# A change to a kernel

A Trainium2 kernel in raw Bass. Each change is traced through the code before it is run; then its result is given, and at the end why.

## The inputs

From the reference program:

~~~python
kernel_name = 'mk_seq_postln_d4_jaxref_r8_6464d3'
~~~

The reference program's inputs, by name, type and shape:

~~~text
L0_attn_x: float32 [1, 1024, 256]
L0_attn_w_project: float32 [768, 256]
L0_attn_w_out: float32 [256, 256]
L0_ffn_w_gate: int8 [256, 1024]
L0_ffn_w_up: int8 [256, 1024]
L0_ffn_w_down: int8 [1024, 256]
L0_ffn_s_gate: float32 [1024]
L0_ffn_s_up: float32 [1024]
L0_ffn_s_down: float32 [256]
L1_attn_Wq: float32 [256, 256]
L1_attn_Wk: float32 [256, 64]
L1_attn_Wv: float32 [256, 64]
L1_attn_Wo: float32 [256, 256]
L1_attn_lam: float32 [16]
L1_ffn_gate_weight: float32 [8, 256]
L1_ffn_gate_w: float32 [8, 176, 256]
L1_ffn_up_w: float32 [8, 176, 256]
L1_ffn_down_w: float32 [8, 256, 176]
L1_ffn_sh_gate_w: float32 [352, 256]
L1_ffn_sh_up_w: float32 [352, 256]
L1_ffn_sh_down_w: float32 [256, 352]
L2_attn_w_qkv: float32 [256, 768]
L2_attn_w_out: float32 [256, 256]
L2_ffn_weight: float32 [256, 256]
L2_ffn_bias: float32 [256]
L3_attn_Wq: float32 [256, 256]
L3_attn_Wk: float32 [256, 256]
L3_attn_Wv: float32 [256, 256]
L3_attn_Wo: float32 [256, 256]
L3_ffn_W_up: float32 [1024, 256]
L3_ffn_W_gate: float32 [1024, 256]
L3_ffn_W_down: float32 [256, 1024]
~~~

## The kernel

This version passes the check below. Parts that the changes do not touch are left out, as marked.

~~~python
from contextlib import ExitStack
import numpy as np
import concourse.bass as bass
from concourse import mybir
F32 = mybir.dt.float32
BF16 = mybir.dt.bfloat16
F32R = mybir.dt.float32r
I32 = mybir.dt.int32
I8 = mybir.dt.int8
ALU = mybir.AluOpType
ACT = mybir.ActivationFunctionType
AX = mybir.AxisListType
TOP_BITS = 12
TOP = -(1 << (24 - TOP_BITS))
P = 128
S = 1024
D = 256
NT = S // P
ND = D // P
HALF = 512
TH = HALF // P
NH, HD = 16, 16
HG = 4
NG = NH // HG
STRIP = 32
ROWS = 64
DUP = ROWS // HD
TWO = P // ROWS
Q_HIGH, K_HIGH = (1, 0, 1, 0), (1, 1, 0, 0)
RING = 3
Q_PARTS = (0, 0, 1, 0, 2, 1, 1, 2)
K_PARTS = (0, 1, 0, 2, 0, 1, 2, 1)
SUB = HD // 2
NEG = -1.0e30
LOWEST = -3.0e38
EPS = 1e-5
ONES_PAIR = float(np.array([0x3F803F80], np.uint32).view(np.float32)[0])
KV = 4
WIN = 64
EW = 5
UW = 8
EXPERTS, F_EXP, F_SH = 8, 176, 352
F_MOE = EXPERTS * F_EXP + F_SH
NF_MOE = -(-F_MOE // P)
F = 1024
NF = F // P
NEXP1 = EXPERTS + 1
C_ID, C_TRI, C_MASK = 0, 128, 256
C_WMASK = 768
C_LOW8, C_LOW4, C_CNT, C_FLOOR, C_LAM = 1536, 1600, 1616, 1624, 1632
C_SG, C_SU, C_GW = 1648, 1656, 1664
C_ALL = 1680
# ... lines 53 to 68 left out
def row_selectors():
    r = np.arange(P)[:, None]
    j, copy, d = (x[None, :] for x in np.unravel_index(np.arange(P), (TWO, DUP, HD)))
    own = r % STRIP == j * HD + d
    parts = [own & (np.array(high)[copy] == k) for high in (Q_HIGH, K_HIGH) for k in (1, 0)]
    parts += [np.broadcast_to(r % ROWS // 2 == i, (P, P)) for i in range(TWO)]
    return np.stack(parts, 1).astype(np.float32)
def windowed_selectors():
    r = np.arange(P)[:, None]
    u, group, d = (x[None, :] for x in np.unravel_index(np.arange(P), (2, len(Q_PARTS), SUB)))
    one = [(r % STRIP == x * HD + u * SUB + d) & (np.array(parts)[group] == k)
           for parts in (Q_PARTS, K_PARTS) for k in range(3) for x in range(TWO)]
    bits = np.where(np.stack(one, 1), 0x3F80, 0).astype(np.uint16)
    return np.ascontiguousarray(bits.reshape(P, -1)).view(np.int32)
def expert_selector():
    f = np.arange(NF_MOE * P)
    owner = np.where(f < EXPERTS * F_EXP, f // F_EXP, EXPERTS)
    one = (owner[None, :] == np.arange(NEXP1)[:, None]) & (f < F_MOE)[None, :]
    return np.tile(one, (3, 1)).astype(np.float32)
def rope_tables():
    inv = (1.0 / 10000.0 ** (np.arange(0, HD, 2, dtype=np.float32) / np.float32(HD))).astype(np.float32)
    f = np.arange(S, dtype=np.float32)[None, :] * np.concatenate([inv, inv])[:, None]
    sign = np.where(np.arange(HD) < HD // 2, -1.0, 1.0)[:, None].astype(np.float32)
    t = np.stack([np.cos(f), np.sin(f) * sign], 1).astype(np.float32)
    return np.ascontiguousarray(np.tile(t, (P // HD, 1, 1)))
ATT, WATT, GLU, MOE, BIN, TERN = range(6)
SUBLAYERS = (ATT, GLU, WATT, MOE, ATT, BIN, ATT, TERN)
LAST_ATT = 6
LEAD = 2
E_EXP = NG * 12 * 2
W_E = ND + 6 + 2 * ND
E_USES = {ATT: 8 + 4 * NG + TH + E_EXP + 2 * NG + 8, WATT: W_E, GLU: 2 * NF + 4, MOE: 2 * NF_MOE + 4, BIN: 4, TERN: 2 * NF + 4}
def e_before(s):
    return sum(E_USES[k] for k in SUBLAYERS[:s]) - (ND if s else 0)
def e_chunk(s, i):
    return e_before(s) + i + 1 + (ND if s and i >= LEAD else 0)
OUT_FIRST = {ATT: 1, GLU: 1, WATT: 0, MOE: 0, BIN: 1, TERN: 1}
def halves_out(s):
    first = OUT_FIRST[SUBLAYERS[s]]
    return first, 1 - first
def halves_in(s):
    return halves_out(s - 1) if s else (0, 1)
STAGES = [(0, 0), (0, 1), (1, 1), (2, 1), (3, 1), (3, 0), (2, 0), (1, 0)]
MIXED = [s for s in STAGES if s[1] != STAGES[-1][1]][-1]
STEPS = [(g, qh, kb) for g, qh in STAGES for kb in range(TH * (qh + 1))]
STEP = {step: n for n, step in enumerate(STEPS)}
def span(qh, kb):
    q0 = max(qh * HALF, kb * P)
    return q0, (qh + 1) * HALF - q0
def operands(first, second):
    def build(kind, side, g, half):
        return kind, side, g, half
    early = [build("b", side, 0, first) for side in "qk"] + [build("s", side, 0, first) for side in "qk"] \
        + [build("s", "q", 1, first), ("x1",)] + [build("b", side, 0, second) for side in "qk"] \
        + [build("s", side, 0, second) for side in "qk"] + [build("s", "k", 1, first)]
    late = [("v", k) for k in range(TH)] + [build("s", side, 1, second) for side in "qk"]
    for pair in ((0, 1), (1, 1)):
        late += [build("b", side, 1, pair[0]) for side in "qk"]
        late += [build("s", side, g, pair[0]) for g in (2, 3) for side in "qk"]
    return early + late
LEAN = 600
class Clock:
    SEEN, FREED, SWITCH, TURN = 230, 90, 95, 4 * 112 + 100
    def __init__(self):
        self.pe = self.act = self.pool = 0
        self.dve = 6500
        self.e, self.r = [0, 0], [0, 0, 0]
    def tensor(self, start, cost):
        self.pe = max(self.pe, start) + cost
    def scalar(self, cost):
        self.act = max(self.act, self.pe + self.SEEN) + cost
        self.e = [self.e[1], self.act + self.FREED]
        return self.act + self.FREED
    def vector(self, cost):
        self.dve = max(self.dve, self.pe + self.SEEN) + cost
        self.r = self.r[1:] + [self.dve + self.FREED]
        return self.dve + self.FREED
def attention_plan(s):
    clock, plan, done, bases = Clock(), [], {}, []
    first, second = halves_in(s)
    build = operands(first, second)
    units = [[("max", g, t, c, i) for t in range(qh * TH, (qh + 1) * TH) for c in range(1 + qh) for i in range(TWO)]
             + [("m", g, qh)] for g, qh in STAGES]
    units = [u for stage in units for u in stage]
    exps = [("exp",) + step + (i,) for step in STEPS for i in range(TWO)]
# ... lines 154 to 157 left out
    def columns(item):
        if item[0] == "max":
            return min((item[2] + 1) * P - item[3] * HALF, HALF)
        return span(item[2], item[3])[1]
# ... lines 162 to 223 left out
    def wanted(item):
        n = STAGES.index((item[1], item[2] // TH))
        need = [("s", side, item[1], half) for side in "qk" for half in range(item[2] // TH + 1)]
        return need + ([("mT",) + STAGES[n - 2]] if n >= 2 else [])
    def ready(item):
        kind = item[0]
# ... lines 230 to 232 left out
        if kind == "m":
            n = STAGES.index(item[1:])
            return done[("mT",) + STAGES[n - 2]] if n >= 2 else 0
        if kind == "mT":
            n = STAGES.index(item[1:])
# ... lines 238 to 262 left out
        if kind == "b":
            if len(bases) >= RING:
                old = bases[-RING]
                if any(("s", old[1], g, old[3]) not in done for g in (2 * old[2], 2 * old[2] + 1)):
                    return None
            return max(clock.e[0], done.get(("x1",), 0) if item[3] == second else 0)
        if kind == "s":
            return max(clock.e[0], done[("b", item[1], item[2] // 2, item[3])])
# ... lines 271 to 294 left out
    if s == 4:
        at = plan.index(("accT",) + STAGES[-3])
        plan[at:at] = [("weights", n) for n in range(6)]
    return plan
W_SOON, W_LATE = halves_in(SUBLAYERS.index(WATT))
W_OUT, W_END = halves_out(SUBLAYERS.index(WATT))
W_FIRST = TH * W_OUT
W_HALVES = [(2, W_SOON), (2, W_LATE)] + [(tile, half) for half in (W_OUT, W_END) for tile in range(2)]
T_ORDER = [TH * half + k for half in (W_OUT, W_END) for k in range(TH)]
UNITS = [(t, g) for t in T_ORDER for g in range(NG)]
def windowed_plan():
    def rows(side, g, half):
        return [("s", side, g, x, half) for x in range(TWO)]
    before = [("R", 0, 0), ("R", 0, 1), ("v", W_SOON), ("x1",)] + [("R", i, k) for i in (1, 2, 3) for k in range(2)] \
# ... lines 309 to 336 left out
PLANS = {s: attention_plan(s) for s, kind in enumerate(SUBLAYERS) if kind == ATT}
W_BEFORE, W_PLAN = windowed_plan()
W_RING = [item for item in W_PLAN if item[0] in ("S", "s")]
def w_banks(item):
    return 2 * (W_RING.index(item) + 1)
def w_tile(item):
    _, side, g, x, half = item
    return W_HALVES.index((2 if side == "k" else g // 2, half))
R_ATT = sum({"max": 2, "accT": 1, "proj": 1}.get(item[0], 0) for item in PLANS[0]) + TH
E_OF = {"b": 1, "v": 1, "s": 1, "mT": 1, "exp": 1, "x1": ND, "outT": ND, "new": ND}
BASES = {s: [item for item in plan if item[0] == "b"] for s, plan in PLANS.items()}
DIAGS = [(g, qh, kb, i) for g, qh in STAGES for kb in range(qh * TH, (qh + 1) * TH) for i in range(2)]
E_BY = {s: {item: sum(E_OF.get(x[0], 0) for x in plan[:n + 1]) for n, item in enumerate(plan)}
        for s, plan in PLANS.items()}
def e_after(s, item):
    plan = PLANS[s]
    return e_before(s) + E_BY[s][item] - (0 if s else ND * (plan.index(item) >= plan.index(("x1",))))
R_GLU = 2 * NF + NT
def uses_of_r(gi):
    n = R_ATT + R_GLU
    for item in W_BEFORE + W_PLAN:
        n += {"R": 1, "v": 1, "uT": 1, "accT": 1, "outT": ND, "proj": 1}.get(item[0], 0)
        if item == ("uT", gi):
            return n
def build(nc, t_in, out):
    with ExitStack() as ctx:
        def sb(name, shape, dt=F32):
            return ctx.enter_context(nc.sbuf_tensor(name, shape, dt))
        def sem(name):
            return ctx.enter_context(nc.semaphore(name))
        with nc.sbuf_tensor("QO", [P, NH * S], BF16) as QO, \
                nc.sbuf_tensor("KO", [P, NH * S], BF16) as KO, \
                nc.sbuf_tensor("PB", [P, 2 * HG * HALF], F32) as PB, \
                nc.sbuf_tensor("parts", [P, 2, 3, S], BF16) as parts, \
                nc.sbuf_tensor("WF", [P, 2 * ND * F_MOE], F32) as WF:
# ... lines 372 to 376 left out
        X = sb("X", [P, NT, D])
        xT = sb("xT", [P, ND, S])
        V = sb("V", [P, NT * NH, STRIP])
        rest = sb("rest", [P, 2, HALF])
        A = sb("A", [P, NT, D])
        acc = sb("acc", [P, 2, HALF])
        WA = [sb(f"WA{i}", [P, ND * 4 * D]) for i in range(2)]
        WB = sb("WB", [P, ND, D])
        biasB = sb("biasB", [P, D])
        sdown = sb("sdown", [P, D])
        cst = sb("cst", [P, C_ALL])
        idb = sb("idb", [P, P], BF16)
        wmaskb = sb("wmaskb", [P, 2, P], BF16)
        ones = sb("ones", [P, P])
        sel_r = sb("sel_r", [P, 3 * TWO, P], F32R)
        ms = sb("ms", [P, 2, HALF], F32R)
        y_f = sb("y_f", [P, 2, HALF])
        junk = sb("junk", [P, 3, HALF], BF16)
        nms_r = sb("nms_r", [P, 2, TH, P], F32R)
        pmx = sb("pmx", [P, 2, 3, NT, HG])
        nm = sb("nm", [P, 2, NT, HG])
        em = sb("em", [P, 2, NT, HG])
        rc = sb("rc", [P, 2, HALF // STRIP])
        stats = sb("stats", [P, NT, 6])
        mv = sb("mv", [P, NT, 2])
        lnv = sb("lnv", [P, 4, TH])
        wm = sb("wm", [P, 6, NT, EXPERTS])
        wmx = sb("wmx", [P, NT, NEXP1])
        wp = sb("wp", [P, NT, 3, NEXP1], BF16)
        tern = sb("tern", [P, 24])
        r12 = sb("r12", [P, NT, NH, 2])
        nm2 = sb("nm2", [P, 4, HG])
        cc = sb("cc", [P, 4, 2, HG])
        q_op = QO[:, :].rearrange("p (h n) -> p h n", h=NH)
        qd, kd = (t[:, :].rearrange("p (g n) -> p g n", g=NH // TWO) for t in (QO_r, KO_r))
        base = parts_r[:, :].rearrange("p (r k n) -> p r k n", r=RING, k=2)
        tri = cst[:, C_MASK:C_MASK + HALF]
        kw_op = KO[:, 0:KV * (WIN + S)].rearrange("p (h n) -> p h n", h=KV)
        q_two = QO[:, :].rearrange("p (g i x n) -> p g x i n", g=NG, i=TWO, x=TWO)
        k_two = KO[:, 0:KV * (WIN + S)].rearrange("p (i x n) -> p x i n", i=TWO, x=TWO)
        sel_w = junk[:, :, :].rearrange("p b n -> p (b n)").rearrange("p (s k x c) -> p s k x c", s=2, k=3, x=TWO)
        piece = parts[:, :, :, :].rearrange("p b k n -> p (b k n)").rearrange("p (i k n) -> p i k n", i=4, k=3)
        hid = [t[:, :].bitcast(F32)[:, 0:NF_MOE * HALF].rearrange("p (f n) -> p f n", f=NF_MOE) for t in (QO, KO)]
# ... lines 420 to 450 left out
        def w_att(s, lo, n):
            w = {0: 0, 2: 1, 4: 0, 6: 1}[s]
            width = 4 * D if s != 2 else 960
            v = WA[w][:, 0:ND * width].rearrange("p (c n) -> p c n", c=ND)
            return v[:, :, lo:lo + n]
        bank = [ctx.enter_context(nc.psum_tensor(f"bank{i}", [P, HALF], F32)) for i in range(3)]
        pair = [ctx.enter_context(nc.psum_tensor(f"pair{i}", [P, 2, HALF], F32)) for i in range(2)]
        pvb = ctx.enter_context(nc.psum_tensor("pvb", [P, HALF], F32))
        r_full, r_free = sem("r_full"), sem("r_free")
        e_full, e_free = sem("e_full"), sem("e_free")
        dve_step = sem("dve_step")
# ... lines 462 to 473 left out
        mp_ready = sem("mp_ready")
# ... lines 475 to 478 left out
        em_ready = sem("em_ready")
# ... lines 480 to 500 left out
        def a_of(s):
            return {0: 0, 4: 1, 6: 2}[s]
# ... lines 503 to 506 left out
        def _(sp):
            def load(dst, src, s):
                sp.dma_start(dst, src).then_inc(s, 16)
# ... lines 510 to 518 left out
            load(WA[1][:, 0:ND * 960], t_in["w_watt"], ld_watt)
            load(WB[:, :, :], t_in["bin_w"], ld_bin)
            load(biasB[:, :], t_in["bin_b"].partition_broadcast(P), ld_bin)
            for s in range(len(SUBLAYERS)):
# ... lines 523 to 531 left out
                if s == 4:
                    sp.wait_ge(mp_ready, len(STAGES) + 2)
                    load(WF[:, 0:2 * ND * F + NF * D], t_in["tern_w"], ld_tern)
                if SUBLAYERS[s] == WATT:
# ... lines 536 to 554 left out
        def _(pool):
            steps = 0
            def step(ins):
                nonlocal steps
                steps += 1
                ins.then_inc(pool_step, 1)
                pool.wait_ge(pool_step, steps)
            def blank_v(n):
                step(pool.memset(V[:, :, :], 0.0))
                pool.memset(V[:, :, HD:HD + 1], 1.0).then_inc(v_blank, 1)
                pool.wait_ge(v_blank, n)
            def last_bits(s):
                for i in range(2 * NF):
                    n = 2 * NF * int(s > 1) + i
                    pool.wait_ge(h_first, n + 1)
                    pool.tensor_tensor(hid_k[i // NF][:, 1, i % NF, :], rest[:, i % 2, :], acc[:, i % 2, :], ALU.subtract)\
                        .then_inc(h_last, 1)
            def causal_half(s, item):
                _, g, qh, kb, i = item
                pool.wait_ge(e_free, e_after(s, item))
                p2 = pb[:, STEP[g, qh, kb] % 2, 2 * i:2 * i + 2, 0:P]
                pool.affine_select(p2, p2, pattern=[[0, 2], [1, P]], compare_op=ALU.is_ge, fill=0.0, base=0,
                                   channel_multiplier=-1).then_inc(causal, 1)
            def low_part(s, n, item):
                pool.wait_ge(e_free, e_after(s, item))
                pool.tensor_tensor(base[:, n % RING, 1, :], y_f[:, n % 2, :], base[:, n % RING, 0, :].bitcast(F32),
                                   ALU.subtract).then_inc(low_ready, 1)
            def ternary():
                for k, w, w_r in ternary_pieces:
                    step(pool.tensor_scalar(tt[:, :], w, tern[:, 6 + k:7 + k], 1.0, ALU.is_gt, ALU.mult))
                    yield
                    step(pool.tensor_scalar(w, w, tern[:, 9 + k:10 + k], 1.0, ALU.is_lt, ALU.mult))
                    yield
                    step(pool.tensor_tensor(w_r, w, tt[:, :], ALU.subtract))
                    yield
                pool.memset(tt[:, 0:1], 0.0).then_inc(tern_ready, 1)
            def attention(s, between):
                n = len(STAGES) * a_of(s)
                for item in PLANS[s]:
                    if item[0] == "b":
                        low_part(s, n, item)
                        n += 1
                        if n == len(STAGES) + 2 and s == 4:
                            pool.wait_ge(xn_ready, NT * s)
                            blank_v(3)
# ... lines 600 to 617 left out
            def lowest(i):
                tile, half = W_HALVES[i]
                rows = P if tile < 2 else KV * HD
                pool.wait_ge(w_mid, i + 1)
                pool.tensor_tensor(piece[0:rows, i % 4, 2, :], w_buf[i % 2][0:rows, 1, :], piece[0:rows, i % 4, 1, :],
                                   ALU.subtract).then_inc(w_lo, 1)
# ... lines 624 to 651 left out
        def _(act):
            e_used = 0
            def e_slot():
                nonlocal e_used
                e_used += 1
                act.wait_ge(e_full, e_used)
                return pair[(e_used - 1) % 2]
            def copy_transposed(half):
                for c in range(ND):
                    ps = e_slot()
                    act.activation(xT[:, c, half * HALF:(half + 1) * HALF], ps[:, 0, :], ACT.Copy).then_inc(e_free, 1)
            def cast_constants():
                act.wait_ge(ld_cst, 16)
                act.activation(idb[:, :], idf, ACT.Copy).then_inc(cast_ready, 1)
                act.activation(wmaskb[:, :, :], cst[:, C_WMASK:C_WMASK + 2 * P].rearrange("p (k n) -> p k n", k=2), ACT.Copy)\
                    .then_inc(cast_ready, 1)
            def attention(s):
                scale = 1.0 / 32 if s == LAST_ATT else 0.25
                a = a_of(s)
                n_acc = ACC0[s]
                n_base = len(STAGES) * a
                if s == 0:
                    act.wait_ge(ld_pick, 16)
# ... lines 675 to 678 left out
                for item in PLANS[s]:
                    if item == ("x1",):
                        if s:
                            copy_transposed(halves_in(s)[1])
                        else:
                            cast_constants()
                    if item[0] == "b":
                        ps = e_slot()[:, 0, :]
                        if n_base >= 2:
                            act.wait_ge(low_ready, n_base - 1)
                        act.activation(y_f[:, n_base % 2, :], ps, ACT.Copy)
                        act.activation(base[:, n_base % RING, 0, :], ps, ACT.Copy).then_inc(e_free, 1)
                        n_base += 1
                    if item[0] == "s":
                        _, side, g, half = item
                        to = qd if side == "q" else kd
                        act.activation(to[:, TWO * g:TWO * g + TWO, half * HALF:(half + 1) * HALF], e_slot()[:, :, :],
                                       ACT.Copy).then_inc(e_free, 1)
                    if item[0] == "mT":
                        _, g, qh = item
                        n = len(STAGES) * a + STAGES.index((g, qh))
                        if s == LAST_ATT:
                            ts = slice(qh * TH, (qh + 1) * TH)
                            act.wait_ge(mp_ready, n + 1)
                            act.activation(em[:, n % 2, ts, :], nm[:, n % 2, ts, :], ACT.Exp, scale=scale)\
                                .then_inc(em_ready, 1)
                        act.activation(ms[:, n % 2, :], e_slot()[:, 0, :], ACT.Copy).then_inc(e_free, 1)
                    if item[0] == "exp":
                        _, g, qh, kb, i = item
                        st = STEP[g, qh, kb]
                        n = span(qh, kb)[1]
                        if s == st == i == 0:
                            act.wait_ge(glu_ready, 2)
                        if st >= 2 and i == 0:
                            act.wait_ge(pv_done, PV0[s] + st - 1)
                        ps = e_slot()
                        act.activation(pb[:, st % 2, 2 * i:2 * i + 2, 0:n], ps[:, :, 0:n], ACT.Exp, scale=scale)\
                            .then_inc(e_free, 1)
                    if item[0] == "acc":
                        _, g, qh = item
                        act.wait_ge(pv_done, PV0[s] + STEP[g, qh, TH * (qh + 1) - 1] + 1)
                        act.activation(acc[:, n_acc % 2, :], pvb[:, :], ACT.Copy).then_inc(acc_ready, 1)
                        n_acc += 1
                    if item[0] == "v":
                        _, k = item
                        act.wait_ge(v_blank, {0: 2, 4: 3, 6: 3}[s])
# ... lines 725 to 727 left out
                    if item[0] in ("outT", "new"):
                        copy_transposed(halves_out(s)[0])
                copy_transposed(halves_out(s)[1])
            def windowed(s):
                n_acc = ACC0[s]
                def highest(i):
                    rows = P if W_HALVES[i][0] < 2 else KV * HD
                    act.wait_ge(w_rows, i + 1)
                    act.activation(piece[0:rows, i % 4, 0, :], w_buf[i % 2][0:rows, 0, :], ACT.Copy).then_inc(w_hi, 1)
                def spread_to(item):
                    _, side, g, x, half = item
                    if side == "q":
                        return q_two[:, g, x, :, half * HALF:(half + 1) * HALF]
                    return k_two[:, x, :, WIN + half * HALF:WIN + (half + 1) * HALF]
                for item in W_BEFORE:
                    if item[0] == "x1":
                        copy_transposed(halves_in(s)[1])
                    if item[0] == "R" and item[2]:
                        highest(item[1])
                    if item[0] == "s":
                        act.activation(spread_to(item), e_slot()[:, :, :], ACT.Copy).then_inc(e_free, 1)
                for item in W_PLAN:
# ... lines 750 to 755 left out
                    if item[0] == "S":
# ... lines 757 to 761 left out
                        for z in range(2):
                            act.wait_ge(wmax_ready, 2 * k + z + 1)
                            for hh in range(HG):
                                last = act.activation(ew[k % EW][:, z, hh, :], slot[:, z, hh * P:(hh + 1) * P], ACT.Exp,
                                                      bias=nm2[:, (2 * k + z) % 4, hh:hh + 1],
                                                      accum_out=r12[:, t, g * HG + hh, z:z + 1])
                            last.then_inc(w_free, 1)
                    if item[0] == "acc":
                        act.wait_ge(pv_done, PV0[s] + item[1] + 1)
                        act.activation(acc[:, n_acc % 2, :], pvb[:, :], ACT.Copy).then_inc(acc_ready, 1)
                        n_acc += 1
                for half in reversed(halves_out(s)):
                    copy_transposed(half)
            def ffn(s, nf, gate_scale, n_hid=None):
                def typed(i):
                    act.wait_ge(h_first, n_hid + i + 1)
                    act.activation(hid_k[i // nf][:, 0, i % nf, :], acc[:, i % 2, :], ACT.Copy).then_inc(h_typed, 1)
                for i in range(2 * nf):
                    fc = i % nf
                    rows = P if nf == NF or fc < nf - 1 else F_MOE - P * (nf - 1)
                    ps = e_slot()
                    act.activation(sg[0:rows, i % 4, :], ps[0:rows, 0, :], ACT.Silu, scale=gate_scale(fc))\
                        .then_inc(e_free, 1)
                    if i == LEAD - 1:
                        copy_transposed(halves_in(s)[1])
                        if SUBLAYERS[s] == MOE:
                            act.wait_ge(logit_max, 1)
                            act.activation(wm[:, 1, :, :], wm[:, 0, :, :], ACT.Exp).then_inc(logit_exp, 1)
                            act.wait_ge(ld_sel, 16)
                            act.activation(selb[:, :], selF[:, :], ACT.Copy).then_inc(cast_ready, 1)
# ... lines 792 to 795 left out
                if s < len(SUBLAYERS) - 1:
                    copy_transposed(halves_out(s)[0])
            for s in range(len(SUBLAYERS)):
                kind = SUBLAYERS[s]
                if kind == ATT:
                    attention(s)
                elif kind == WATT:
                    windowed(s)
                elif kind == GLU:
                    ffn(s, NF, lambda fc: cst[:, C_SG + fc:C_SG + fc + 1], 0)
                elif kind == MOE:
                    ffn(s, NF_MOE, lambda fc: 1.0)
                elif kind == TERN:
                    ffn(s, NF, lambda fc: tern[:, 12:13], 2 * NF)
                else:
                    for half in (halves_in(s)[1], halves_out(s)[0]):
                        copy_transposed(half)
        @block.vector
        def _(dve):
            r_used = 0
            steps = 0
            def r_slot():
                nonlocal r_used
                r_used += 1
                dve.wait_ge(r_full, r_used)
                return bank[(r_used - 1) % 3]
            def r_done(ins):
                ins.then_inc(r_free, 1)
            def r_wait():
                dve.wait_ge(r_free, r_used)
            def step(ins):
                nonlocal steps
                steps += 1
                ins.then_inc(dve_step, 1)
                dve.wait_ge(dve_step, steps)
            def split(x, hi, mid, lo, tmp):
                step(dve.tensor_copy(hi, x))
                step(dve.tensor_tensor(tmp, x, hi, ALU.subtract))
                step(dve.tensor_copy(mid, tmp))
                return dve.tensor_tensor(lo, tmp, mid, ALU.subtract)
# ... lines 836 to 850 left out
            def post(s, k):
                half = halves_out(s)[k]
                for t in range(half * TH, (half + 1) * TH):
                    residual(s, t)
                normalise(s, k)
            def normalise(s, k, which=(0, 1, 2)):
                t0 = halves_out(s)[k] * TH
                v, y, w = lnv[:, 0, :], lnv[:, 1, :], lnv[:, 2, :]
                def refine():
                    step(dve.scalar_tensor_tensor(w, y, -0.5, y, ALU.mult, ALU.mult))
                    step(dve.tensor_tensor(w, w, v, ALU.mult))
                    step(dve.scalar_tensor_tensor(y, w, 1.5, y, ALU.add, ALU.mult))
                if 0 in which:
                    for t in range(t0, t0 + TH):
                        last = dve.bn_aggr(mv[:, t, :], stats[:, t, :])
                    step(last)
                    step(dve.tensor_scalar(v, mv[:, t0:t0 + TH, 1], EPS, None, ALU.add))
                    step(dve.tensor_scalar(y.bitcast(I32), v.bitcast(I32), 1, None, ALU.logical_shift_right))
                    step(dve.tensor_scalar(y.bitcast(I32), y.bitcast(I32), -1.0, float(0x5F3759DF), ALU.mult, ALU.add))
# ... lines 870 to 872 left out
                if 2 in which:
                    for t in range(t0, t0 + TH):
                        dve.tensor_scalar(X[:, t, :], X[:, t, :], mv[:, t, 0:1], lnv[:, 1, t - t0:t - t0 + 1],
                                          ALU.subtract, ALU.mult).then_inc(xn_ready, 1)
                    dve.wait_ge(xn_ready, NT * s + TH * (k + 1))
            def prepare_weights(n):
                if n == 0:
                    dve.wait_ge(ld_bin, 32)
                    dve.scalar_tensor_tensor(rest[:, :, 0:D], WB[:, :, :], -1.0, WB[:, :, :], ALU.mult, ALU.max)\
                        .then_inc(abs_ready, 1)
                    dve.wait_ge(abs_ready, 1)
                    step(dve.tensor_scalar(WB[:, :, :], WB[:, :, :], 0.0, 2.0, ALU.is_ge, ALU.mult))
                    step(dve.tensor_scalar(WB[:, :, :], WB[:, :, :], 1.0, None, ALU.subtract))
                if n == 1:
                    ps = r_slot()
                    r_done(dve.tensor_scalar(carry[:, :], ps[:, 0:D], 1.0 / D, None, ALU.mult))
                    r_wait()
                    dve.tensor_tensor(WB[:, :, :], WB[:, :, :], carry[:, :].unsqueeze(1).to_broadcast([P, ND, D]),
                                      ALU.mult).then_inc(bin_ready, 1)
                if n in (2, 3):
# ... lines 893 to 906 left out
            def down_weights():
                dve.wait_ge(ld_glu, 16 * 3)
                dve.tensor_copy(WF_r[:, 2 * ND * F:2 * ND * F + NF * D], raw[:, 2 * ND * F:2 * ND * F + NF * D])\
                    .then_inc(glu_ready, 1)
            def maximum(b, t, c, j):
                n = min((t + 1) * P - c * HALF, HALF)
                ps = r_slot()
                to = pmx[:, b, c, t, j:j + 1]
                if (t + 1) * P - c * HALF <= HALF:
                    r_done(dve.tensor_tensor_reduce(junk[:, (r_used - 1) % 3, 0:n], ps[:, 0:n], tri[:, HALF - n:HALF], 1.0, LOWEST,
                                                    ALU.add, ALU.max, accum_out=to))
                else:
                    r_done(dve.tensor_reduce(to, ps[:, 0:n], AX.X, ALU.max))
            def attention(s):
# ... lines 921 to 925 left out
                for item in PLANS[s]:
# ... lines 927 to 938 left out
                    if item[0] == "max":
# ... lines 940 to 942 left out
                        for j in range(TWO):
                            maximum(STAGES.index((g, t // TH)) % 2, t, c, TWO * i + j)
                    if item[0] == "m":
                        _, g, qh = item
                        n = STAGES.index((g, qh))
                        b = n % 2
                        ts = slice(qh * TH, (qh + 1) * TH)
                        r_wait()
                        step(dve.tensor_reduce(nm[:, b, ts, :], pmx[:, b, :, ts, :].rearrange("p c t j -> p t j c"),
                                               AX.X, ALU.max, negate=True))
                        if n >= 2:
                            dve.wait_ge(e_free, e_after(s, ("mT",) + STAGES[n - 2]))
                        rows = nms_r[:, n % 2, :, :].rearrange("p t (j x) -> p t j x", j=TWO)[:, :, :, 0:2 * TWO]\
                            .rearrange("p t j (i k) -> p t i j k", k=2)
                        top, low = rows[:, :, :, :, 0], rows[:, :, :, :, 1]
                        m = nm[:, b, ts, :].rearrange("p t (i j) -> p t i j", j=TWO)
                        step(dve.tensor_copy(top, m))
                        dve.tensor_tensor(low, m, top.bitcast(F32), ALU.subtract).then_inc(mp_ready, 1)
                        if (s, n) == (0, 0):
                            down_weights()
                    if item[0] == "accT":
                        _, g, qh = item
                        t0 = qh * TH
                        if s == LAST_ATT:
                            dve.wait_ge(em_ready, STAGES.index((g, qh)) + 1)
                        r_wait()
                        ps = r_slot()[:, :].rearrange("p (t h c) -> p t h c", t=TH, h=HG)
                        o = A[:, t0:t0 + TH, g * HG * HD:(g + 1) * HG * HD].rearrange("p t (h d) -> p t h d", d=HD)
                        den = rc[:, 0, :].rearrange("p (t h) -> p t h", h=HG)
                        inv = rc[:, 1, :].rearrange("p (t h) -> p t h", h=HG)
                        wide = inv.unsqueeze(3).to_broadcast([P, TH, HG, HD])
                        if s != LAST_ATT:
                            step(dve.reciprocal(inv, ps[:, :, :, HD]))
                            r_done(dve.tensor_tensor(o, ps[:, :, :, 0:HD], wide, ALU.mult))
                        else:
                            e = em[:, STAGES.index((g, qh)) % 2, t0:t0 + TH, :]
                            cnt = cst[:, C_CNT + t0:C_CNT + t0 + TH].unsqueeze(2).to_broadcast([P, TH, HG])
                            num = big[:, :].rearrange("p (t h d) -> p t h d", t=TH, h=HG)
                            w = wsuf[:, t0:t0 + TH, g * HG * HD:(g + 1) * HG * HD]\
                                .rearrange("p t (h d) -> p t h d", d=HD)
                            step(dve.tensor_tensor(den, e, cnt, ALU.mult))
                            step(dve.tensor_tensor(den, ps[:, :, :, HD], den, ALU.add))
                            step(dve.reciprocal(inv, den))
                            step(dve.tensor_tensor(num, w, e.unsqueeze(3).to_broadcast([P, TH, HG, HD]), ALU.mult))
                            step(dve.tensor_tensor(num, ps[:, :, :, 0:HD], num, ALU.add))
                            r_done(dve.tensor_tensor(o, num, wide, ALU.mult))
                    if item[0] == "proj":
                        residual(s, TH * halves_out(s)[0] + item[1])
                    if item[0] == "norm":
                        normalise(s, 0)
                if SUBLAYERS[s + 1] in (GLU, TERN):
                    split_x(s + 1, 0)
                post(s, 1)
            def windowed(s):
                dve.wait_ge(ld_rope, 32)
                def rotate(i, k):
                    tile, half = W_HALVES[i]
                    rows, sc = (P, SUB ** -0.5) if tile < 2 else (KV * HD, 1.0)
                    x = w_buf[i % 2]
                    if i >= 2 and k == 0:
                        dve.wait_ge(w_lo, i - 1)
                    r_done(dve.scalar_tensor_tensor(x[0:rows, k, :], r_slot()[0:rows, :], sc,
                                                    rope[0:rows, k, half * HALF:(half + 1) * HALF], ALU.mult, ALU.mult))
                    if k:
                        r_wait()
                        dve.tensor_tensor(x[0:rows, 0, :], x[0:rows, 0, :], x[0:rows, 1, :], ALU.add).then_inc(w_rows, 1)
                        turned.append(i)
                def v_tiles(half):
                    dve.wait_ge(w_blank, 1)
                    dst = v_own[:, half * TH:(half + 1) * TH, :, 0:HD]
                    r_done(dve.tensor_copy(dst, r_slot()[:, 0:TH * KV * HD].rearrange("p (t h d) -> p t h d", t=TH, h=KV)))
                    r_wait()
                    dve.nop().then_inc(v_there, 1)
                def middle(i):
                    rows = P if W_HALVES[i][0] < 2 else KV * HD
                    dve.wait_ge(w_hi, i + 1)
                    x, left = (w_buf[i % 2][0:rows, k, :] for k in range(2))
                    step(dve.tensor_tensor(left, x, piece[0:rows, i % 4, 0, :], ALU.subtract))
                    dve.tensor_copy(piece[0:rows, i % 4, 1, :], left).then_inc(w_mid, 1)
                def ratio(k):
                    t, g = UNITS[k]
                    b = k % 4
                    heads = slice(g * HG, (g + 1) * HG)
                    if k >= 4:
                        dve.wait_ge(u_ready, k - 3)
                    dve.wait_ge(w_free, w_banks(("S", k)))
                    step(dve.reciprocal(cc[:, b, 0, :], r12[:, t, heads, 1]))
                    dve.tensor_tensor(cc[:, b, 1, :], cc[:, b, 0, :], r12[:, t, heads, 0], ALU.mult).then_inc(ratio_ready, 1)
# ... lines 1031 to 1119 left out
            def copy_weights():
                ps = r_slot()
                r_done(dve.tensor_copy(wT[0:3 * NEXP1, :], ps[0:3 * NEXP1, :].bitcast(BF16)))
            def split_x(s, k):
                which = int(s > 1)
                dve.wait_ge(e_free, e_chunk(s, LEAD) - 1 if k else e_before(s) - ND)
                n = 2 * which + k
                f, fr = x_k[k]
                half = halves_in(s)[k]
                x = xT[:, :, half * HALF:(half + 1) * HALF]
                step(dve.tensor_scalar(f[:, 0].bitcast(I32), x.bitcast(I32), TOP, None, ALU.bitwise_and))
                dve.tensor_tensor(fr[:, 1], x, f[:, 0], ALU.subtract).then_inc(x_rest, 1)
                dve.wait_ge(x_rest, n + 1)
                dve.tensor_copy(fr[:, 0], f[:, 0]).then_inc(x_first, 1)
                dve.wait_ge(x_first, n + 1)
            def short_ffn(s, up_scale):
                which = int(s > 1)
                for half in range(2):
                    for fc in range(NF):
                        i = half * NF + fc
                        n = 2 * NF * which + i
                        ps = r_slot()
                        dve.wait_ge(e_free, e_chunk(s, i))
                        if i >= 2:
                            dve.wait_ge(h_last, n - 1)
                        r_done(dve.scalar_tensor_tensor(rest[:, i % 2, :], ps[:, :], up_scale(fc), sg[:, i % 4, :],
                                                        ALU.mult, ALU.mult))
                        r_wait()
                        if i >= 2:
                            dve.wait_ge(h_typed, n - 1)
                        dve.tensor_scalar(acc[:, i % 2, :].bitcast(I32), rest[:, i % 2, :].bitcast(I32),
                                          TOP, None, ALU.bitwise_and).then_inc(h_first, 1)
                        if i == 2:
                            split_x(s, 1)
                    post(s, half)
            def moe(s):
                nf = NF_MOE
                def rows(fc):
                    return P if fc < nf - 1 else F_MOE - P * (nf - 1)
                def gated(i):
                    n = rows(i % nf)
                    ps = r_slot()
                    dve.wait_ge(e_free, e_chunk(s, i))
                    r_done(dve.tensor_tensor(sgu[0:n, i % 3, :], ps[0:n, :], sg[0:n, i % 4, :], ALU.mult))
                def weighted(i):
                    n = rows(i % nf)
                    ps = r_slot()
                    r_done(dve.tensor_tensor(hid[i // nf][0:n, i % nf, :], ps[0:n, :], sgu[0:n, i % 3, :], ALU.mult))
# ... lines 1168 to 1197 left out
        def _(pe):
# ... lines 1199 to 1201 left out
            def r_slot():
                nonlocal r_used
                r_used += 1
                if r_used > 3:
                    pe.wait_ge(r_free, r_used - 3)
                return bank[(r_used - 1) % 3]
            def e_slot():
                nonlocal e_used
                e_used += 1
                if e_used > 2:
                    pe.wait_ge(e_free, e_used - 2)
                return pair[(e_used - 1) % 2]
            def x_ready(half):
                if x_at[half]:
                    pe.wait_ge(e_free, x_at[half])
            def over_width(ps, w, x):
                for c in range(ND):
                    last = pe.matmul(ps, w(c), x(c), start=(c == 0), stop=(c == ND - 1))
                return last
            def transpose_tiles(ps, src, half, c):
                for tt_ in range(TH):
                    last = pe.transpose(ps[:, tt_ * P:(tt_ + 1) * P], src[:, half * TH + tt_, c * P:(c + 1) * P], idf)
                return last
            def transpose_half(src, half):
                for c in range(ND):
                    transpose_tiles(e_slot()[:, 0, :], src, half, c).then_inc(e_full, 1)
            def new_x(s, half):
                pe.wait_ge(xn_ready, NT * s + TH * (halves_out(s).index(half) + 1))
                transpose_half(X, half)
                x_at[half] = e_used
            def project_tile(t, w):
                ps = r_slot()
                over_width(ps[:, 0:D], lambda c: xT[:, c, t * P:(t + 1) * P], lambda c: w[:, c, :]).then_inc(r_full, 1)
            def project_out(s, half, w):
                for t in range(half * TH, (half + 1) * TH):
                    project_tile(t, w)
            def last_half_out(s, w, new_first):
                half = halves_out(s)[1]
                pe.wait_ge(r_free, r_used)
                transpose_half(A, half)
                if new_first:
                    new_x(s, 1 - half)
                pe.wait_ge(e_free, e_used)
                project_out(s, half, w)
            def attention(s):
# ... lines 1247 to 1249 left out
                for item in PLANS[s]:
# ... lines 1251 to 1334 left out
                    if item[0] == "pv":
# ... lines 1336 to 1342 left out
                        if (g, qh, kb, 1) in DIAGS:
                            pe.wait_ge(causal, len(DIAGS) * a + DIAGS.index((g, qh, kb, 1)) + 1)
                        for j in range(HG):
                            last = pe.matmul(pvb[j * STRIP:(j + 1) * STRIP, q0 - qh * HALF:HALF],
# ... lines 1347 to 1370 left out
                def tile_rows(i, k):
                    tile, half = W_HALVES[i]
                    rows, at = ((P, tile * P + k * D) if tile < 2 else (KV * HD, 2 * D + k * KV * HD))
                    x_ready(half)
                    w = w_att(s, at, rows)
                    ps = r_slot()
                    over_width(ps[0:rows, :], lambda c: w[:, c, :],
                               lambda c: xT[:, c, half * HALF:(half + 1) * HALF]).then_inc(r_full, 1)
                def v_tiles(half):
                    w = w_att(s, 2 * D + 2 * KV * HD, KV * HD)
                    x_ready(half)
                    ps = r_slot()
                    for k in range(TH):
                        t = half * TH + k
                        last = over_width(ps[:, k * KV * HD:(k + 1) * KV * HD], lambda c: xT[:, c, t * P:(t + 1) * P],
                                          lambda c: w[:, c, :])
                    last.then_inc(r_full, 1)
                def spread(item, ps):
                    _, side, g, x, half = item
                    at = w_tile(item)
                    pe.wait_ge(w_lo, at + 1)
                    for k in range(3):
                        for i in range(TWO):
                            r0 = ((g % 2 * TWO if side == "q" else 0) + i) * STRIP
                            last = pe.matmul(ps[:, i, :], sel_w[r0:r0 + STRIP, ("q", "k").index(side), k, x, :],
                                             piece[r0:r0 + STRIP, at % 4, k, :], start=(k == 0), stop=(k == 2))
                            if k == 2 and i < TWO - 1:
                                yield last
                    yield last
# ... lines 1400 to 1486 left out
            def short_ffn(s):
                which = int(s > 1)
                assert e_used == e_before(s)
                pe.wait_ge(*((glu_ready, 2) if s == 1 else (tern_ready, 1)))
                def gate_up(half):
                    pe.wait_ge(x_rest, 2 * which + half + 1)
                    pe.wait_ge(x_first, 2 * which + half + 1)
                    for fc in range(NF):
                        if (half, fc) == (0, LEAD):
                            new_x(s - 1, halves_in(s)[1])
                        for side in range(2):
                            ps = e_slot()[:, 0, :] if side == 0 else r_slot()[:, :]
                            for c in range(ND):
                                for k in range(2):
                                    last = pe.matmul(ps, gu_r[:, c, side, fc * P:(fc + 1) * P], x_k[half][1][:, k, c, :],
                                                     start=(c + k == 0), stop=(c + k == 2))
                            last.then_inc((e_full, r_full)[side], 1)
                def down(half):
                    n = NF * (2 * which + half + 1)
                    pe.wait_ge(h_last, n)
                    pe.wait_ge(h_typed, n)
                    for k in range(TH):
                        ps = r_slot()
                        at = k * P
                        for fc in range(NF):
                            for part in range(2):
                                last = pe.matmul(ps[:, 0:D], hid_k[half][:, part, fc, at:at + P], wd_r[:, fc, :],
                                                 start=(fc + part == 0), stop=(fc + part == NF))
                        last.then_inc(r_full, 1)
                gate_up(0)
                down(0)
                gate_up(1)
                if s < len(SUBLAYERS) - 1:
                    new_x(s, halves_out(s)[0])
                down(1)
            def moe(s):
# ... lines 1523 to 1525 left out
                def rows(fc):
                    return P if fc < nf - 1 else F_MOE - P * (nf - 1)
                def project(ps, side, i):
                    k, fc = divmod(i, nf)
                    half = halves_in(s)[k]
                    n = rows(fc)
                    return over_width(ps[0:n, :], lambda c: gu_moe[:, c, side, fc * P:fc * P + n],
                                      lambda c: xT[:, c, half * HALF:(half + 1) * HALF])
                def gate(i):
                    project(e_slot()[:, 0, :], 0, i).then_inc(e_full, 1)
                def up(i):
                    project(r_slot(), 1, i).then_inc(r_full, 1)
                def weights(i):
                    k, fc = divmod(i, nf)
                    half = halves_in(s)[k]
                    n = rows(fc)
                    pe.matmul(r_slot()[0:n, :], selb[:, fc * P:fc * P + n],
                              wT[0:3 * NEXP1, half * HALF:(half + 1) * HALF], start=True, stop=True).then_inc(r_full, 1)
                def down(k):
                    pe.wait_ge(r_free, r_used)
                    for t in range(TH):
                        ps = r_slot()
                        at = t * P
                        for fc in range(nf):
                            n = rows(fc)
                            last = pe.matmul(ps[:, 0:D], hid[k][0:n, fc, at:at + P], wd_moe[0:n, fc, :],
                                             start=(fc == 0), stop=(fc == nf - 1))
                        last.then_inc(r_full, 1)
                first, second = halves_in(s)
                x_ready(first)
                for i in range(LEAD):
                    gate(i)
                    up(i)
                new_x(s - 1, second)
                ps = r_slot()
                for t in range(NT):
                    x_ready(t // TH)
                    last = over_width(ps[:, t * EXPERTS:(t + 1) * EXPERTS], lambda c: xT[:, c, t * P:(t + 1) * P],
                                      lambda c: cst[:, C_GW + c * EXPERTS:C_GW + (c + 1) * EXPERTS])
# ... lines 1565 to 1575 left out
                for i in range(LEAD + 1):
                    weights(i)
                for k, half in enumerate((first, second)):
                    x_ready(half)
                    for i in range(max(k * nf, LEAD + 1), (k + 1) * nf):
                        if i > LEAD + 1:
                            gate(i)
                        up(i)
                        weights(i)
                    if k:
                        new_x(s, first)
                    else:
                        pe.wait_ge(ld_moed, 16)
                    down(k)
            for s in range(len(SUBLAYERS)):
                kind = SUBLAYERS[s]
                if kind == ATT:
                    attention(s)
                elif kind == WATT:
                    windowed(s)
                elif kind == GLU:
                    short_ffn(s)
                elif kind == MOE:
                    moe(s)
                elif kind == TERN:
                    short_ffn(s)
                else:
                    pe.wait_ge(bin_ready, 1)
                    first, second = halves_in(s)
                    x_ready(first)
                    project_out(s, first, WB)
                    new_x(s - 1, second)
                    x_ready(second)
                    project_out(s, second, WB)
                    new_x(s, first)
def arrange(i):
    g = {k: np.asarray(v) for k, v in i.items()}
    def chunks(a):
        return np.ascontiguousarray(a.reshape(-1, P, a.shape[1]).transpose(1, 0, 2))
    x = g["L0_attn_x"].reshape(S, D)
    swap = (np.arange(HD) + HD // 2) % HD
    wq, wk = g["L1_attn_Wq"], g["L1_attn_Wk"]
    wqs = wq.reshape(D, NH, HD)[:, :, swap].reshape(D, NH * HD)
    wks = wk.reshape(D, KV, HD)[:, :, swap].reshape(D, KV * HD)
    cst = constants()
    cst[:, C_LAM:C_LAM + NH] = g["L1_attn_lam"][None, :]
    cst[:, C_SG:C_SG + NF] = g["L0_ffn_s_gate"].reshape(NF, P).T
    cst[:, C_SU:C_SU + NF] = g["L0_ffn_s_up"].reshape(NF, P).T
    cst[:, C_GW:C_GW + ND * EXPERTS] = chunks(g["L1_ffn_gate_weight"].T).reshape(P, -1)
    gate = np.concatenate([g["L1_ffn_gate_w"].reshape(-1, D), g["L1_ffn_sh_gate_w"]], 0).T
    up = np.concatenate([g["L1_ffn_up_w"].reshape(-1, D), g["L1_ffn_sh_up_w"]], 0).T
    down = np.concatenate([g["L1_ffn_down_w"].transpose(0, 2, 1).reshape(-1, D), g["L1_ffn_sh_down_w"].T,
                           np.zeros((NF_MOE * P - F_MOE, D), np.float32)], 0)
    flat = lambda a: np.ascontiguousarray(a).reshape(P, -1)
    return {
        "pick": row_selectors().reshape(P, -1),
        "x": chunks(x),
        "xT": chunks(x.T),
        "cst": cst,
        "sel": expert_selector(),
        "rope": rope_tables(),
        "sel_w": windowed_selectors(),
        "w_att0": flat(chunks(np.concatenate([g["L0_attn_w_project"].T, g["L0_attn_w_out"].T], 1))),
        "w_watt": flat(chunks(np.concatenate([wq, wqs, wk, wks, g["L1_attn_Wv"], g["L1_attn_Wo"]], 1))),
        "w_att2": flat(chunks(np.concatenate([g["L2_attn_w_qkv"], g["L2_attn_w_out"]], 1))),
        "w_att3": flat(chunks(np.concatenate([g[f"L3_attn_{k}"] for k in ("Wq", "Wk", "Wv", "Wo")], 1))),
        "glu_gu": flat(chunks(np.concatenate([g["L0_ffn_w_gate"], g["L0_ffn_w_up"]], 1))).view(np.int32),
        "glu_d": flat(chunks(g["L0_ffn_w_down"])).view(np.int32),
        "glu_sd": np.ascontiguousarray(g["L0_ffn_s_down"]),
        "moe_gu": flat(chunks(np.concatenate([gate, up], 1))),
        "moe_d": chunks(down),
        "bin_w": chunks(g["L2_ffn_weight"].T),
        "bin_b": np.ascontiguousarray(g["L2_ffn_bias"]),
        "tern_w": np.concatenate([flat(chunks(np.concatenate([g["L3_ffn_W_up"].T, g["L3_ffn_W_gate"].T], 1))),
                                  flat(chunks(g["L3_ffn_W_down"].T))], 1),
    }
def kernel(**inputs):
    import concourse.bacc as bacc
    from concourse.bass_utils import run_bass_kernel_spmd
    nc = bacc.Bacc("TRN2", target_bir_lowering=False, num_devices=1,
                   dynamic_dma_scratch_size=2048)
    arrays = arrange(inputs)
    t_in = {k: nc.dram_tensor("in_" + k, a.shape, mybir.dt.from_np(a.dtype), kind="ExternalInput").ap()
            for k, a in arrays.items()}
    out = nc.dram_tensor("out", (1, S, D), F32, kind="ExternalOutput").ap()
    build(nc, t_in, out)
    return run_bass_kernel_spmd(nc, [{"in_" + k: a for k, a in arrays.items()}], core_ids=[0]).results[0]["out"]
~~~

## The check

Each version is built for the chip and then run in the instruction-level simulator with its race detector on. The run must end, and the outputs must be finite and agree with the reference within bounds. A version can fail by a data race, a semaphore race, a deadlock, NaN or inf, wrong values, a read of memory that it has not written, or a refusal by the build. The simulator fills memory that was never written with NaN and refuses most reads of bytes that still belong to an earlier tile. The race detector takes semaphore waits and drains, with what follows from them, as order. Queue order serves between TensorE's matmuls and transposes, except in the row-tile case below; on another engine it does not order a compute instruction's write after an earlier compute instruction's read, whatever the distance. It also counts as data races, when nothing orders them, two engines on one PSUM bank and 32-partition quadrant, reads included; two matmuls from different row tiles of one tiling mode into one bank and quadrant; and two Pool instructions in which different Q7 cores both read or both write the same 16 partitions, the cores being counted from each operand's start partition. A wait on an engine's compute instruction covers its earlier compute instructions. Most reads of SBUF or PSUM bytes last written under another tensor's name are refused, padding included.

## Change 1, to the kernel above

~~~diff
--- before.py
+++ after.py
@@ -102,7 +102,7 @@
     return sum(E_USES[k] for k in SUBLAYERS[:s]) - (ND if s else 0)
 def e_chunk(s, i):
     return e_before(s) + i + 1 + (ND if s and i >= LEAD else 0)
-OUT_FIRST = {ATT: 1, GLU: 1, WATT: 0, MOE: 0, BIN: 1, TERN: 1}
+OUT_FIRST = {ATT: 1, GLU: 1, WATT: 0, MOE: 0, BIN: 0, TERN: 1}
 def halves_out(s):
     first = OUT_FIRST[SUBLAYERS[s]]
     return first, 1 - first
@@ -395,7 +395,7 @@
         nms_r = sb("nms_r", [P, 2, TH, P], F32R)
         pmx = sb("pmx", [P, 2, 3, NT, HG])
         nm = sb("nm", [P, 2, NT, HG])
-        em = sb("em", [P, 2, NT, HG])
+        em = sb("em", [P, 4, NT, HG])
         rc = sb("rc", [P, 2, HALF // STRIP])
         stats = sb("stats", [P, NT, 6])
         mv = sb("mv", [P, NT, 2])
@@ -700,7 +700,7 @@
                         if s == LAST_ATT:
                             ts = slice(qh * TH, (qh + 1) * TH)
                             act.wait_ge(mp_ready, n + 1)
-                            act.activation(em[:, n % 2, ts, :], nm[:, n % 2, ts, :], ACT.Exp, scale=scale)\
+                            act.activation(em[:, n % 4, ts, :], nm[:, n % 2, ts, :], ACT.Exp, scale=scale)\
                                 .then_inc(em_ready, 1)
                         act.activation(ms[:, n % 2, :], e_slot()[:, 0, :], ACT.Copy).then_inc(e_free, 1)
                     if item[0] == "exp":
@@ -975,7 +975,7 @@
                             step(dve.reciprocal(inv, ps[:, :, :, HD]))
                             r_done(dve.tensor_tensor(o, ps[:, :, :, 0:HD], wide, ALU.mult))
                         else:
-                            e = em[:, STAGES.index((g, qh)) % 2, t0:t0 + TH, :]
+                            e = em[:, STAGES.index((g, qh)) % 4, t0:t0 + TH, :]
                             cnt = cst[:, C_CNT + t0:C_CNT + t0 + TH].unsqueeze(2).to_broadcast([P, TH, HG])
                             num = big[:, :].rearrange("p (t h d) -> p t h d", t=TH, h=HG)
                             w = wsuf[:, t0:t0 + TH, g * HG * HD:(g + 1) * HG * HD]\
@@ -1601,13 +1601,12 @@
                     short_ffn(s)
                 else:
                     pe.wait_ge(bin_ready, 1)
-                    first, second = halves_in(s)
-                    x_ready(first)
-                    project_out(s, first, WB)
-                    new_x(s - 1, second)
-                    x_ready(second)
-                    project_out(s, second, WB)
-                    new_x(s, first)
+                    for half in halves_out(s):
+                        if half == halves_in(s)[1]:
+                            new_x(s - 1, half)
+                        x_ready(half)
+                        project_out(s, half, WB)
+                    new_x(s, halves_out(s)[0])
 def arrange(i):
     g = {k: np.asarray(v) for k, v in i.items()}
     def chunks(a):
~~~

### Trace

1. The hunks, in order.
   - `OUT_FIRST[BIN]` goes from 1 to 0. It changes `halves_out(5)`, `halves_in(6)` and hence `PLANS[6]`, plus the half indices of X and xT.
   - `em` goes from `[P, 2, NT, HG]` to `[P, 4, NT, HG]`, from 256 to 512 bytes per partition.
   - The ACT write in `mT` now indexes `em` by `n % 4`; `nm` keeps `n % 2`.
   - The DVE read in `accT` now indexes `em` by stage modulo 4.
   - The TensorE BIN branch is reordered: `halves_out(s)` drives projection, and `new_x(s - 1, half)` comes before its projection. It touches `e_full`, `r_full`, `xn_ready`, `pair` and `bank`.

2. Halves. `SUBLAYERS` has ATT at 4, BIN at 5, ATT at 6. `halves_out(4)` is (1, 0), so `halves_in(5)` is still (1, 0). `halves_out(5)` was (1, 0) and is now (0, 1). `halves_in(6)` becomes (0, 1), while `halves_out(6)` and TERN's input stay (1, 0).

3. TensorE BIN by hand. For half 0, `half == halves_in(s)[1]` is 0 == 0, so `new_x(4, 0)` runs, then `x_ready(0)` and `project_out(5, 0, WB)`. For half 1 the test is false, so `x_ready(1)` and `project_out(5, 1, WB)` follow. Last comes `new_x(5, 0)`. Two `new_x` calls give four E uses, and `E_USES[BIN]` is 4. Counts after BIN are unchanged.

4. Can `new_x(4, 0)` at the start block for ever? It waits `xn_ready >= 32 + 4 * 2 = 40`. DVE reaches 40 in `post(s, 1)` at the end of `attention(4)`, which needs the residuals of half 0. TensorE has issued that projection before BIN, in `last_half_out`: `project_out(s, half, w)` with half 0. Nothing DVE needs for it sits behind the new wait. `new_x(5, 0)` waits 40 + 4 = 44; `post(5, 0)` takes `halves_out(5)[0]` = 0, the half projected first. The exact DVE BIN call is left out, but `post` and `normalise` derive their half from the same function. The wait is met.

5. ACT BIN copies `(halves_in(s)[1], halves_out(s)[0])`, now (0, 0). TensorE transposes half 0 of sublayer 4's output, then half 0 of sublayer 5's. Both go to the xT half they belong to, in E order. Then `x1` of attention 6 copies `halves_in(6)[1]` = 1, which matches a `new_x(5, 1)` waiting for 48.

6. Does the second copy overwrite xT half 0 while it is still read? The readers are the matmuls of `project_out(5, 0, WB)`, issued before the transposes of `new_x(5, 0)`. ACT waits `e_full` from those transposes. The Trainium skill's TensorE page states that matmuls start and complete in program order, so the increment covers the readers. The first copy also follows `last_half_out`'s projection reads in the same way. For the read after write, `x_at[half] = e_used` and `x_ready` wait for the copies.

7. X rows: DVE rewrites rows 0..3 in the residual and normalise of sublayer 5. TensorE reads the old rows in `new_x(4, 0)`, and DVE's first BIN `r_slot` waits an `r_full` issued after those transposes. Rows 4..7 were transposed before BIN's projections. Both are ordered. The `bank` ring is still taken through `r_slot` eight times, first four tiles then four.

8. `em` slots. `STAGES` have qh = 0, 1, 1, 1, 1, 0, 0, 0 for n = 0..7. Slot 0 takes n = 0 (tiles 0..3) and n = 4 (tiles 4..7). Slot 1 takes n = 1 (tiles 4..7) and n = 5 (tiles 0..3). Slots 2 and 3 pair (2, 6) and (3, 7), again with opposite qh. No byte of `em` is written twice in attention 6, so no write after read remains. Writer and reader agree: ACT's n is 8 * 2 + index, and 16 is a multiple of 4. The read waits `em_ready >= index + 1`, and index + 1 is reached only by that stage's Exp, provided `mT` items keep stage order.

9. `nm` keeps two slots. Stage 3 reuses stage 1's bytes, as 4 reuses 2 and 7 reuses 5. DVE's reduce in `m` stands before its wait on `e_after(s, ("mT",) + STAGES[n - 2])`, so could it overwrite `nm` while ACT's Exp of stage n - 2 reads it? If `accT` of n - 2 precedes `m` of n, its `em_ready` wait orders it. If the new plan puts it later, another path is needed. `wanted` demands `mT` of stage n - 2 before the first `max` of stage n.
   After that transpose, the second further E use on TensorE waits `e_free, e_used - 2`, which covers ACT's copy and the Exp ahead of it. A later `max` matmul then carries that order to DVE through `r_full`.

10. Are there two such E uses before the last `max`? A qh = 1 stage has 4 * 2 * 2 = 16 `max` items, each with two banks, against 16 `exp` items, each an E slot. The clock model interleaves them, so the path very probably exists. The ranking code and the lines before DVE's `max` loop are left out, so the exact order cannot be printed. It stays a residual risk, not a finding.

11. `PLANS[6]` with input order (0, 1): `operands(0, 1)` builds half 0 first, `x1` between, then half 1. Sublayers 0 and 4 already have this order: `halves_in(0)` is (0, 1) and MOE's output is (0, 1). E totals per plan do not depend on the order. The part of the plan particular to `LAST_ATT` (suffix sums, the source of `wsuf`) is left out.

12. Space. The five block tensors take 32768 + 32768 + 16384 + 12288 + 28160 = 122368 bytes. The printed `sb` calls add 101360, making 223728 before the change and 223984 after. The SBUF partition is 229376 bytes; with 2048 of DMA scratch taken off, 227328 remain, leaving 3344. The left-out lines appear to hold views, so 256 bytes more should fit.

13. Operands: `em` stays F32 in SBUF, written by ACT and read by DVE, with the same row shapes. No new name is read.

14. Weighing: the BIN reorder is consistent across TensorE, ACT and DVE, and the `em` slots cannot collide. The riskiest access is the `nm` overwrite in `m` at stages 3, 4 and 7, closed by TensorE's `pe.wait_ge(e_free, e_used - 2)` and the following `r_full`, as far as the plan interleaves exps with maxima. The forecast is a pass, with a data race on `nm` or an unseen plan constraint as the remaining risk.

Verdict before the run: it passes the check (chance of passing: 77 in 100).

### Result

The version passed the check. It also gave the right result on a Trainium2 chip.

## Why change 1 passed

A near version failed with a data race:

~~~text
RaceCondition: Single-core race (core 0)
READ(em) without proper synchronization with prior op WRITE(em) which is Activation instruction #830, but this READ is only synchronized with Activation instructions through #827.
Prior Instruction I-2582 : ACT Activation wait:S[mp_ready]>=24 out=[dt.float32@em_set+32:[[64, 128], [1, 16]]] in=[dt.float32@nm_set+32:[[64, 128], [1, 16]], 0, 0.03125, 0] func=ActivationFunctionType.Exp  update:S[em_ready]++1
[cut]
~~~

From that version to this one:

~~~diff
--- before.py
+++ after.py
@@ -396,5 +396,5 @@
         pmx = sb("pmx", [P, 2, 3, NT, HG])
         nm = sb("nm", [P, 2, NT, HG])
-        em = sb("em", [P, 2, NT, HG])
+        em = sb("em", [P, 4, NT, HG])
         rc = sb("rc", [P, 2, HALF // STRIP])
         stats = sb("stats", [P, NT, 6])
@@ -701,5 +701,5 @@
                             ts = slice(qh * TH, (qh + 1) * TH)
                             act.wait_ge(mp_ready, n + 1)
-                            act.activation(em[:, n % 2, ts, :], nm[:, n % 2, ts, :], ACT.Exp, scale=scale)\
+                            act.activation(em[:, n % 4, ts, :], nm[:, n % 2, ts, :], ACT.Exp, scale=scale)\
                                 .then_inc(em_ready, 1)
                         act.activation(ms[:, n % 2, :], e_slot()[:, 0, :], ACT.Copy).then_inc(e_free, 1)
@@ -976,5 +976,5 @@
                             r_done(dve.tensor_tensor(o, ps[:, :, :, 0:HD], wide, ALU.mult))
                         else:
-                            e = em[:, STAGES.index((g, qh)) % 2, t0:t0 + TH, :]
+                            e = em[:, STAGES.index((g, qh)) % 4, t0:t0 + TH, :]
                             cnt = cst[:, C_CNT + t0:C_CNT + t0 + TH].unsqueeze(2).to_broadcast([P, TH, HG])
                             num = big[:, :].rearrange("p (t h d) -> p t h d", t=TH, h=HG)
~~~

The easiest break is in `em` during attention 6. The new half order rebuilds `PLANS[6]`, and ACT may then run the Exp of stage n before DVE's `accT` of stage n - 2 has read its values. That Exp's own wait is for `mp_ready`, which ties it to the `accT` read only where DVE makes that read before `m` of stage n.

The near version shows this. Its write waits `mp_ready` >= 24, so n = 23, stage 7, and lands at `em_set+32`: slot 1, tiles 0..3. With `n % 2`, stage 5 holds the same bytes. Stage 7's own reader waits `em_ready` >= 8 and is covered, so the unordered reader is likely stage 5's `accT`, whose wait is `em_ready` >= 6.

`em[:, n % 4, ts, :]`, the matching read and the wider tile put stage 5 in slot 1 and stage 7 in slot 3. Every slot then pairs opposite qh, so no byte is written twice in the attention.

The rule, from the message and the stated check: a read must be ordered with every write to its bytes, and `em_ready` orders it only with its own and earlier stages. Before the change, two slots passed with input order (1, 0). What protected them is likely `accT` of stage 5 preceding `m` of stage 7 on DVE, so `mp_ready` ordered the write; the plan code is left out.

The trace in hindsight. The forecast was right for the right reason: step 8 decided it, by showing that four slots leave no reuse of `em` bytes. Steps 9 and 10 left open whether `nm`, still two slots, is overwritten under ACT's Exp; they rested on the omitted plan code, and the run settles that doubt for this plan. Step 9 did not list stage 6 over stage 0, and step 10 counted only a qh = 1 stage, although stage 7 has 8 `max` items against 8 `exp` items. The pass also settles that the wider `em` fits (step 12), though not what the left-out lines hold, and it shows no fault from step 8's assumed stage order of `mT` or step 4's unseen DVE branch.

To carry over. When a change reorders a generated schedule, check for each rotating buffer whether the writer waits for the reader of the same bytes; where only a "ready" semaphore exists, count the slots and sub-ranges to see whether any byte is reused at all.
